# Conditioned attention with residual, then a conditioned GRU over time

A Trainium2 kernel in raw Bass, and a series of changes to it. Each change is traced through the code, then its result is given.

The kernel adds a two-key attention (a sigmoid) to `x`, then runs a GRU over T steps in groups of `GS` = 4, with two groups per trip of the dynamic loop. Each gate owns two PSUM banks, split into two parity halves of four steps: ScalarE seeds a half with `vcond`, the PE adds the projected input (`project`) and the recurrence (`recur`) without clearing, and ScalarE reads it through Sigmoid or Tanh. VectorE forms `rh`, the new state and its fp16 parts, GpSimd splits the weights beforehand, and `x_hi`/`x_lo` hold the split input of one group at a time. Explicit semaphores order the engines. Within an engine, the Trainium skill's page "PSUM — Partial Sum Buffer" states that ScalarE's queue is strict FIFO and that matmuls start and complete in program order.

## The inputs

The reference program's inputs, by name, type and shape:

~~~text
x: float32 [64, 64, 256]
cond_1024: float32 [64, 256]
L0_cond_W_q: float32 [256, 256]
L0_cond_b_q: float32 [256]
L0_cond_W_kv: float32 [256, 512]
L0_cond_b_kv: float32 [512]
L0_cond_no_op_k: float32 [1, 16, 1, 16]
L0_cond_no_op_v: float32 [1, 16, 1, 16]
L0_cond_W_proj: float32 [256, 256]
L0_cond_b_proj: float32 [256]
L1_cond_W_z: float32 [256, 256]
L1_cond_U_z: float32 [256, 256]
L1_cond_C_z: float32 [256, 256]
L1_cond_b_z: float32 [256]
L1_cond_W_r: float32 [256, 256]
L1_cond_U_r: float32 [256, 256]
L1_cond_C_r: float32 [256, 256]
L1_cond_b_r: float32 [256]
L1_cond_W: float32 [256, 256]
L1_cond_U: float32 [256, 256]
L1_cond_C: float32 [256, 256]
L1_cond_b: float32 [256]
~~~

## The kernel

This version passes the check below.

~~~python
from contextlib import ExitStack
import concourse.bass as bass
from concourse import mybir
F32 = mybir.dt.float32
F32R = mybir.dt.float32r
F16 = mybir.dt.float16
I32 = mybir.dt.int32
BF16 = mybir.dt.bfloat16
ALU = mybir.AluOpType
ACT = mybir.ActivationFunctionType
P = 128
HEADS = 16
HALF = 8
GB = 8
TS = 16
GS = 4
BQ, NK, NV, BKV, BP, BZ, BR, BC = 0, 2, 4, 6, 10, 12, 14, 16
VECTORS = 18
H_SCALE = 2.0 ** 10
U_TOP = 2.0 ** 14
Z, R, C = 0, 1, 2
def build(nc, x, condT_vectors, consts, W_qT, W_kv, W_proj, W_z, U_z, C_z, W_r, U_r, C_r, W, U, C_, out):
    B, T, D = x.shape
    KC = D // P
    G = B // GB
    SLICES = T // TS
    PAIRS = TS // 2
    HD = D // HEADS
    assert B == 64 and KC == 2 and HD * HALF == P and GB * HEADS == P and G == 8
    with ExitStack() as ctx:
        def sb(name, shape, dt=F32):
            return ctx.enter_context(nc.sbuf_tensor(name, shape, dt))
        def sem(name):
            return ctx.enter_context(nc.semaphore(name))
        ps = ctx.enter_context(nc.psum_tensor("ps", [P, 8, 512], F32))
        cst = sb("cst", [P, P + HALF + GB])
        ident = cst[:, 0:P]
        head_mask = cst[:, P:P + HALF]
        batch_mask = cst[:, P + HALF:]
        small = sb("small", [P, KC * B + VECTORS])
        condT = small[:, 0:KC * B].rearrange("p (k b) -> p k b", k=KC)
        bias = small[:, KC * B:]
        wqT = sb("wqT", [P, 2, D])
        wkv = sb("wkv", [P, KC, 2 * D])
        wp = sb("wp", [P, KC, D])
        w_in = [sb(f"w_in{g}", [P, KC, D]) for g in range(3)]
        w_rec = [sb(f"w_rec{g}", [P, KC, D]) for g in range(3)]
        w_hi = [sb(f"w_hi{g}", [P, KC, D], F32R) for g in range(3)]
        w_lo = [sb(f"w_lo{g}", [P, KC, D], F32R) for g in range(3)]
        u_part = {g: [sb(f"u{g}_{n}", [P, KC, D], F16 if g == Z else BF16) for n in range(2 if g == Z else 3)]
                  for g in (Z, R, C)}
        w_cond = [sb(f"w_cond{g}", [P, KC, D]) for g in range(3)]
        xn = sb("xn", [P, 2, PAIRS, D])
        kv_off = sb("kv_off", [P, 4])
        dkv = sb("dkv", [P, 4, B])
        blk = sb("blk", [P, 4, B, HALF])
        dq = sb("dq", [P, KC, G, 2, GB * HALF])
        s_off = sb("s_off", [P, G])
        nproj = sb("nproj", [P, G, D])
        x_off = sb("x_off", [P, KC])
        vcond = sb("vcond", [P, 3, KC, B])
        zeros = sb("zeros", [P, 512], BF16)
        xT = sb("xT", [P, KC, T, B])
        x_hi = sb("x_hi", [P, KC, GS * B], F32R)
        x_lo = sb("x_lo", [P, KC, GS * B], F32R)
        w1 = sb("w1", [P, G, TS * GB])
        w1m = sb("w1m", [P, G, TS * GB])
        hs = sb("hs", [P, 2, KC, B])
        h16 = [sb(f"h16_{n}", [P, KC, B], F16) for n in range(2)]
        r_g = sb("r_g", [P, KC, B])
        z_g = sb("z_g", [P, KC, B])
        c_g = sb("c_g", [P, KC, B])
        rh = sb("rh", [P, KC, B])
        rh16 = [sb(f"rh16_{n}", [P, KC, B], F16) for n in range(2)]
        u_max = sb("u_max", [P, 1])
        u_top = sb("u_top", [P, 1])
        u_pow = sb("u_pow", [P, 1])
        u_scale = sb("u_scale", [P, 1])
        scale = sb("scale", [P, 1])
        unscale = sb("unscale", [P, 1])
        keep = sb("keep", [P, KC, B])
        zc = sb("zc", [P, KC, B])
        y = sb("y", [P, 2, KC, 2, B])
        small_in = sem("small_in")
        wkv_in = sem("wkv_in")
        attn_in = sem("attn_in")
        x_in = [sem(f"x_in{s}") for s in range(SLICES)]
        gate_in = [sem("gate_in_z"), sem("gate_in_r"), sem("gate_in_c")]
        uz_in = sem("uz_in")
        cond_w_in = sem("cond_w_in")
        out_done = sem("out_done")
        kv_ready = sem("kv_ready")
        pe_prep = sem("pe_prep")
        act_prep = sem("act_prep")
        dve_prep = sem("dve_prep")
        turn_ready = sem("turn_ready")
        xT_act = sem("xT_act")
        xT_dve = sem("xT_dve")
        score_ready = sem("score_ready")
        w1_ready = sem("w1_ready")
        w1m_ready = sem("w1m_ready")
        attn_ready = sem("attn_ready")
        x1_ready = sem("x1_ready")
        zeros_ready = sem("zeros_ready")
        v_ready = sem("v_ready")
        clean = sem("clean")
        seeded = [sem("seeded_z"), sem("seeded_r"), sem("seeded_c")]
        hs_ready = sem("hs_ready")
        h16_ready = [[sem(f"h16_{n}_ready{k}") for k in range(KC)] for n in range(2)]
        r_pre = [sem(f"r_pre{k}") for k in range(KC)]
        z_pre = [sem(f"z_pre{k}") for k in range(KC)]
        c_pre = [sem(f"c_pre{k}") for k in range(KC)]
        r_ready = [sem(f"r_ready{k}") for k in range(KC)]
        z_ready = sem("z_ready")
        c_ready = [sem(f"c_ready{k}") for k in range(KC)]
        rh_ready = sem("rh_ready")
        rh16_ready = [[sem(f"rh16_{n}_ready{k}") for k in range(KC)] for n in range(2)]
        projected = sem("projected")
        u_max_ready = sem("u_max_ready")
        u_top_ready = sem("u_top_ready")
        scale_ready = sem("scale_ready")
        x_hi_ready = sem("x_hi_ready")
        x_lo_ready = sem("x_lo_ready")
        split = sem("split")
        w_split = sem("w_split")
        zc_ready = [sem(f"zc_ready{k}") for k in range(KC)]
        y_ready = sem("y_ready")
        yT_ready = sem("yT_ready")
        o_ready = sem("o_ready")
        GATE_BANK = {R: 0, Z: 2, C: 4}
        YT_BANK = 6
        GROUPS = T // GS
        assert GROUPS % 2 == 0 and GROUPS >= 4
        def gate(g, m, par, v, n=1):
            at = (par * GS + v) * B
            return ps[:, GATE_BANK[g] + m, at:at + n * B]
        def gate_both(g, par, v, n=1):
            at = (par * GS + v) * B
            return ps[:, GATE_BANK[g]:GATE_BANK[g] + KC, at:at + n * B]
        def x1_of(grp, k):
            return xT[:, k, bass.ds(grp * GS, GS), :].rearrange("p t b -> p (t b)")
        def pair_of(p):
            return xT[:, :, bass.ds(2 * p, 2), :].rearrange("p k t b -> p k (t b)")
        def n_blocks(n):
            for g in range(2):
                for j in range(2):
                    yield (g, j, nproj[j * 64:(j + 1) * 64, 2 * n + g, :],
                           ps[g * 64:(g + 1) * 64, n, j * D:(j + 1) * D])
        def value(eng, v):
            return v if isinstance(v, int) else eng.snap(v)
        def groups(eng, body):
            body(0, 0, first=True)
            with eng.Fori(0, GROUPS // 2 - 1) as i:
                body(2 * i + 1, 1)
                body(2 * i + 2, 0)
            body(GROUPS - 1, 1, last=True)
        block = ctx.enter_context(nc.Block())
        @block.sync
        def _(sp):
            def weights(src, dst, arrived):
                sp.dma_start(dst[:], src.rearrange("(k p) n -> p k n", p=P)).then_inc(arrived, 16)
            def load_x(s):
                for q in range(2):
                    src = x[:, s * TS:(s + 1) * TS, :].rearrange("b (i q) d -> q b i d", q=2)[q]
                    sp.dma_start(xn[q * B:(q + 1) * B, s % 2], src).then_inc(x_in[s], 16)
            sp.dma_start(small[:], condT_vectors).then_inc(small_in, 16)
            sp.dma_start(cst[:], consts).then_inc(small_in, 16)
            weights(W_qT, wqT, attn_in)
            weights(W_proj, wp, attn_in)
            weights(U_z, w_rec[Z], uz_in)
            load_x(0)
            for g, w, u in ((R, W_r, U_r), (C, W, U)):
                weights(w, w_in[g], gate_in[g])
                weights(u, w_rec[g], gate_in[g])
            load_x(1)
            weights(W_z, w_in[Z], gate_in[Z])
            for g, w in ((R, C_r), (Z, C_z), (C, C_)):
                weights(w, w_cond[g], cond_w_in)
            for s in range(2, SLICES):
                sp.wait_ge(turn_ready, 4 * (s - 1))
                load_x(s)
            with sp.Fori(0, T // 2) as pair:
                sp.wait_ge(o_ready, pair + 1)
                for q in range(2):
                    dst = out.rearrange("b (i q) (k e) -> q b i k e", q=2, k=KC)[q][:, bass.ds(pair, 1)]
                    src = pair_of(pair)[q * B:(q + 1) * B]
                    sp.dma_start(dst.rearrange("b i k e -> b (i k) e"), src).then_inc(out_done, 16)
            sp.wait_ge(out_done, 16 * T)
        @block.tensor
        def _(pe):
            mm = nc.tensor.matmul
            pe.wait_ge(small_in, 16 * 2)
            pe.wait_ge(wkv_in, 16)
            for o in range(4):
                for k in range(KC):
                    i = mm(ps[:, o // 2, (o % 2) * B:(o % 2 + 1) * B], wkv[:, k, o * P:(o + 1) * P], condT[:, k, :],
                           start=(k == 0), stop=(k == KC - 1))
                if o % 2:
                    i.then_inc(kv_ready, 1)
            pe.wait_ge(attn_in, 16 * 2)
            pe.wait_ge(dve_prep, 3)
            for k in range(KC):
                for j in range(2):
                    for n in range(2):
                        i = mm(ps[:, 4 + 2 * k + j, n * 256:(n + 1) * 256], wqT[:, j, k * P:(k + 1) * P],
                               blk[:, j, n * B // 2:(n + 1) * B // 2, :], start=True, stop=True)
                    i.then_inc(pe_prep, 1)
            pe.wait_ge(dve_prep, 5)
            for n in range(G // 2):
                for j in range(2):
                    i = mm(ps[:, n, j * D:(j + 1) * D], blk[:, 2 + j, 2 * n * GB:2 * (n + 1) * GB, :],
                           wp[:, j, :], start=True, stop=True)
                i.then_inc(pe_prep, 1)
            def offsets():
                for m in range(KC):
                    for j in range(2):
                        mm(ps[:, 7, m:m + 1], wp[:, j, m * P:(m + 1) * P], bias[:, NV + j:NV + j + 1],
                           start=(j == 0), stop=(j == 1))
                for g in range(G):
                    for j in range(2):
                        i = mm(ps[j * 64:(j + 1) * 64, 7, 8 + g:9 + g], blk[:, j, g * GB:(g + 1) * GB, :],
                               bias[:, BQ + j:BQ + j + 1], start=True, stop=True)
                i.then_inc(pe_prep, 1)
            def v_products():
                pe.wait_ge(cond_w_in, 16 * 3)
                for g in range(3):
                    for m in range(KC):
                        for k in range(KC):
                            i = mm(ps[:, 0, (g * KC + m) * B:(g * KC + m + 1) * B],
                                   w_cond[g][:, k, m * P:(m + 1) * P], condT[:, k, :],
                                   start=(k == 0), stop=(k == KC - 1))
                i.then_inc(pe_prep, 1)
            def turn(s, half):
                pe.wait_ge(x_in[s], 32)
                for q in (2 * half, 2 * half + 1):
                    if q == 0 and s == 0:
                        pe.wait_ge(act_prep, 3)
                    elif q % 2 == 0:
                        pe.wait_ge(xT_act, 2 * s + half)
                    elif 2 * s + half:
                        pe.wait_ge(xT_dve, 2 * s + half)
                    for k in range(KC):
                        for p in range(2):
                            i = nc.tensor.transpose(
                                ps[:, q % 2, k * 256 + p * P:k * 256 + (p + 1) * P],
                                xn[:, s % 2, 2 * q + p, k * P:(k + 1) * P], ident)
                    i.then_inc(turn_ready, 1)
            def set_bits(bank):
                mm(ps[:, bank, :], zeros[:, 0:P], zeros[:], start=True, stop=True).then_inc(clean, 1)
            pe.wait_ge(dve_prep, 6)
            offsets()
            turn(0, 0)
            turn(0, 1)
            pe.wait_ge(dve_prep, 8)
            pe.wait_ge(zeros_ready, 1)
            for s in range(SLICES):
                pe.wait_ge(xT_act, 2 * s + 2)
                pe.wait_ge(xT_dve, 2 * s + 2)
                if s:
                    pe.wait_ge(w1_ready, G * s)
                for g in range(G):
                    for k in range(KC):
                        i = mm(ps[:, 2 + g // 4, (g % 4) * P:(g % 4 + 1) * P], dq[:, k, g],
                               xT[:, k, s * TS:(s + 1) * TS, g * GB:(g + 1) * GB],
                               start=(k == 0), stop=(k == KC - 1))
                    if g % 4 == 3:
                        i.then_inc(score_ready, 1)
                if s == SLICES - 1:
                    v_products()
                    set_bits(1)
                for gh in range(2):
                    if s < SLICES - 1:
                        turn(s + 1, gh)
                    pe.wait_ge(w1m_ready, 2 * s + gh + 1)
                    if gh and s == SLICES - 1:
                        set_bits(2)
                        set_bits(3)
                    for m in range(KC):
                        if gh == 0 and m == 0 and s:
                            pe.wait_ge(x1_ready, 4 * s)
                        bank = ps[:, 4 + gh * 2 + m].rearrange("p (t c) -> p t c", c=4 * GB)
                        for gl in range(4):
                            i = mm(bank[:, :, gl * GB:(gl + 1) * GB],
                                   nproj[:, gh * 4 + gl, m * P:(m + 1) * P], w1m[:, gh * 4 + gl],
                                   start=True, stop=True)
                        i.then_inc(attn_ready, 1)
            pe.wait_ge(v_ready, 1)
            set_bits(0)
            pe.wait_ge(x1_ready, 4 * (SLICES - 1) + 2)
            set_bits(4)
            set_bits(5)
            def add(dst, lhsT, rhs):
                return mm(dst, lhsT, rhs, start=False, stop=False, skip_group_check=True)
            PASSES = [(m, k, n) for ns in ((0, 1), (2,)) for m in range(KC) for k in range(KC) for n in ns]
            def project(g, which, par):
                for m, k, n in PASSES[which]:
                    w, xp = ((w_hi, x_hi), (w_lo, x_hi), (w_hi, x_lo))[n]
                    i = add(gate(g, m, par, 0, GS), w[g][:, k, m * P:(m + 1) * P], xp[:, k])
                if g == C and which.stop == len(PASSES):
                    i.then_inc(projected, 1)
            def recur(g, par, v, n, blocks, parts, ready, one_more, done=None):
                for m in range(KC):
                    for k in blocks:
                        if m == 0:
                            pe.wait_ge(ready[n][k], one_more)
                        for w in range(len(u_part[g]) - n):
                            i = add(gate(g, m, par, v), u_part[g][w][:, k, m * P:(m + 1) * P], parts[n][:, k])
                    if done:
                        i.then_inc(done[m], 1)
            WHILE_RH = [None, slice(0, 1), slice(2, 3), slice(6, 8)]
            WHILE_H = [((R, slice(0, 8)),),
                       ((R, slice(8, 12)), (C, slice(1, 2)), (Z, slice(0, 3))),
                       ((Z, slice(3, 8)), (C, slice(3, 6))),
                       ((Z, slice(8, 12)), (C, slice(8, 12)))]
            def group(grp, par, first=False, last=False):
                for v in range(GS):
                    one_more = value(pe, GS * grp + v + 1)
                    recur(R, par, v, 0, (0,), h16, h16_ready, one_more)
                    if v == 1 and not last:
                        pe.wait_ge(seeded[Z], grp + 2)
                    recur(Z, par, v, 0, (0,), h16, h16_ready, one_more)
                    recur(R, par, v, 0, (1,), h16, h16_ready, one_more)
                    recur(R, par, v, 1, (0, 1), h16, h16_ready, one_more, r_pre)
                    recur(Z, par, v, 0, (1,), h16, h16_ready, one_more)
                    recur(Z, par, v, 1, (0, 1), h16, h16_ready, one_more, z_pre)
                    if not (first and v < 2):
                        pair = 2 * grp + v // 2 - 1
                        if v % 2 == 0:
                            pe.wait_ge(y_ready, 2 * pair + 2)
                            if not first:
                                pe.wait_ge(o_ready, pair)
                        i = nc.tensor.transpose(ps[:, YT_BANK, (v % 2) * P:(v % 2 + 1) * P],
                                                y[:, (v // 2 + 1) % 2, v % 2].rearrange("p t b -> p (t b)"), ident)
                        if v % 2:
                            i.then_inc(yT_ready, 1)
                    if first and v == 0:
                        pe.wait_ge(seeded[C], 2)
                        project(C, slice(0, len(PASSES)), 0)
                    if WHILE_RH[v] and not last:
                        project(C, WHILE_RH[v], 1 - par)
                    recur(C, par, v, 0, (0,), rh16, rh16_ready, one_more)
                    recur(C, par, v, 0, (1,), rh16, rh16_ready, one_more)
                    recur(C, par, v, 1, (0, 1), rh16, rh16_ready, one_more, c_pre)
                    if not last:
                        for g, which in WHILE_H[v]:
                            if v == 0:
                                pe.wait_ge(seeded[g], grp + 2)
                                pe.wait_ge(x_hi_ready, KC * (grp + 2))
                            if v == 1 and g == R:
                                pe.wait_ge(x_lo_ready, KC * (grp + 2))
                            if g == Z:
                                pe.wait_ge(z_ready, one_more)
                            if g == C:
                                pe.wait_ge(c_ready[PASSES[which][-1][0]], one_more)
                            project(g, which, 1 - par)
            pe.wait_ge(x_lo_ready, KC)
            pe.wait_ge(w_split, 6)
            for g in (Z, R):
                pe.wait_ge(seeded[g], 1)
                project(g, slice(0, len(PASSES)), 0)
            groups(pe, group)
            pe.wait_ge(y_ready, T)
            pe.wait_ge(o_ready, T // 2 - 1)
            for k in range(KC):
                i = nc.tensor.transpose(ps[:, YT_BANK, k * P:(k + 1) * P],
                                        y[:, 1, k].rearrange("p t b -> p (t b)"), ident)
            i.then_inc(yT_ready, 1)
        @block.scalar
        def _(act):
            act.dma_start(wkv[:], W_kv.rearrange("(k p) n -> p k n", p=P)).then_inc(wkv_in, 16)
            nc.scalar.preload_act_table(ACT.Sigmoid)
            act.wait_ge(pe_prep, 2)
            nc.scalar.copy(dq[:, 0, :, 0, :], ps[:, 4].rearrange("p (g n) -> p g n", g=G))
            nc.scalar.copy(dq[:, 0, :, 1, :], ps[:, 5].rearrange("p (g n) -> p g n", g=G)).then_inc(act_prep, 1)
            for n in range(2):
                act.wait_ge(pe_prep, 5 + n)
                for g, j, dst, src in n_blocks(n):
                    i = nc.scalar.copy(dst, src)
                i.then_inc(act_prep, 1)
            def turned(s):
                for q in (0, 2):
                    act.wait_ge(turn_ready, 4 * s + q + 1)
                    nc.scalar.copy(
                        xT[:, :, bass.ds(s * TS + 4 * q, 4), :].rearrange("p k t b -> p k (t b)"),
                        ps[:, 0].rearrange("p (k n) -> p k n", k=KC)).then_inc(xT_act, 1)
            def softmax(s, gh):
                for g in range(4 * gh, 4 * gh + 4):
                    if g % 4 == 0:
                        act.wait_ge(score_ready, 2 * s + g // 4 + 1)
                    nc.scalar.activation(w1[:, g], ps[:, 2 + g // 4, (g % 4) * P:(g % 4 + 1) * P],
                                         ACT.Sigmoid, bias=s_off[:, g:g + 1]).then_inc(w1_ready, 1)
            def round_x1(grp, k):
                nc.scalar.copy(x_hi[:, k], x1_of(grp, k)).then_inc(x_hi_ready, 1)
            turned(0)
            act.wait_ge(dve_prep, 9)
            with act.Fori(0, SLICES - 1) as s:
                softmax(s, 0)
                softmax(s, 1)
                turned(s + 1)
            act.wait_ge(x1_ready, 4)
            for k in range(KC):
                round_x1(0, k)
            softmax(SLICES - 1, 0)
            softmax(SLICES - 1, 1)
            def seed(g, par):
                nc.scalar.copy(
                    gate_both(g, par, 0, GS).rearrange("p k (t b) -> p k t b", t=GS),
                    vcond[:, g].rearrange("p k (u b) -> p k u b", u=1).broadcast_to([P, KC, GS, B])
                ).then_inc(seeded[g], 1)
            act.wait_ge(v_ready, 2)
            for g, banks in ((Z, 3), (R, 4), (C, 6)):
                act.wait_ge(clean, banks)
                seed(g, 0)
            seed(C, 1)
            def copy_pair(pair):
                act.wait_ge(yT_ready, pair + 1)
                nc.scalar.copy(pair_of(pair), ps[:, YT_BANK, 0:D].rearrange("p (k e) -> p k e", k=KC)
                               ).then_inc(o_ready, 1)
            def group(grp, par, first=False, last=False):
                for v in range(GS):
                    one_more = value(act, GS * grp + v + 1)
                    if v == 0 and not last:
                        if not first:
                            act.wait_ge(projected, grp + 1)
                            seed(C, 1 - par)
                            round_x1(grp + 1, 0)
                    for m in range(KC):
                        act.wait_ge(r_pre[m], one_more)
                        nc.scalar.activation(r_g[:, m], gate(R, m, par, v), ACT.Sigmoid,
                                             scale=1 / H_SCALE).then_inc(r_ready[m], 1)
                    if v == 0 and not last:
                        seed(R, 1 - par)
                    act.wait_ge(z_pre[KC - 1], one_more)
                    nc.scalar.activation(z_g[:], gate_both(Z, par, v), ACT.Sigmoid,
                                         scale=unscale[:, 0:1]).then_inc(z_ready, 1)
                    if v == 0 and not last:
                        if first:
                            act.wait_ge(projected, 1)
                            round_x1(1, 0)
                        round_x1(grp + 1, 1)
                    for m in range(KC):
                        act.wait_ge(c_pre[m], one_more)
                        nc.scalar.activation(c_g[:, m], gate(C, m, par, v), ACT.Tanh,
                                             scale=1 / H_SCALE).then_inc(c_ready[m], 1)
                    if v == 0 and not last:
                        seed(Z, 1 - par)
                    if v % 2 and not (first and v < 2):
                        copy_pair(2 * grp + v // 2 - 1)
            groups(act, group)
            copy_pair(T // 2 - 1)
        @block.vector
        def _(dve):
            def per_column(v, n):
                return v.rearrange("p (c u) -> p c u", u=1).broadcast_to([P, v.shape[1], n])
            nc.vector.memset(zeros[:], 0.0).then_inc(zeros_ready, 1)
            nc.vector.memset(hs[:, 1], 0.0).then_inc(hs_ready, 1)
            for k in range(KC):
                for n in range(2):
                    nc.vector.memset(h16[n][:, k], 0.0).then_inc(h16_ready[n][k], 1)
            dve.wait_ge(small_in, 16 * 2)
            nc.vector.tensor_tensor(kv_off[:], bias[:, BKV:BKV + 4], bias[:, NK:NK + 4],
                                    ALU.subtract).then_inc(dve_prep, 1)
            dve.wait_ge(dve_prep, 1)
            for n, rows in enumerate((slice(0, 2), slice(2, 4))):
                dve.wait_ge(kv_ready, n + 1)
                nc.vector.tensor_tensor(dkv[:, rows], ps[:, n, 0:2 * B].rearrange("p (o b) -> p o b", o=2),
                                        per_column(kv_off[:, rows], B), ALU.add).then_inc(dve_prep, 1)
                dve.wait_ge(dve_prep, 2 + 2 * n)
                for o in (2 * n, 2 * n + 1):
                    i = nc.vector.tensor_tensor(
                        blk[:, o], per_column(dkv[:, o], HALF),
                        head_mask.rearrange("p (u h) -> p u h", u=1).broadcast_to([P, B, HALF]), ALU.mult)
                i.then_inc(dve_prep, 1)
            dve.wait_ge(uz_in, 16)
            nc.vector.tensor_reduce(u_max[:], w_rec[Z][:].rearrange("p k n -> p (k n)"), mybir.AxisListType.X,
                                    ALU.max, apply_absolute_value=True).then_inc(u_max_ready, 1)
            dve.wait_ge(pe_prep, 4)
            for j in range(2):
                i = nc.vector.tensor_copy(dq[:, 1, :, j, :], ps[:, 6 + j].rearrange("p (g n) -> p g n", g=G))
            i.then_inc(dve_prep, 1)
            dve.wait_ge(u_top_ready, 1)
            nc.vector.tensor_scalar(u_pow[:].bitcast(I32), u_top[:].bitcast(I32), 0x7F800000, None,
                                    ALU.bitwise_and).then_inc(scale_ready, 1)
            dve.wait_ge(scale_ready, 1)
            nc.vector.tensor_scalar(unscale[:], u_pow[:], 2.0 ** -40, 1 / (U_TOP * H_SCALE),
                                    ALU.max, ALU.mult).then_inc(scale_ready, 1)
            dve.wait_ge(scale_ready, 2)
            nc.vector.reciprocal(scale[:], unscale[:]).then_inc(scale_ready, 1)
            dve.wait_ge(scale_ready, 3)
            nc.vector.tensor_scalar(u_scale[:], scale[:], 1 / H_SCALE, None, ALU.mult).then_inc(scale_ready, 1)
            for n in range(2):
                dve.wait_ge(pe_prep, 7 + n)
                for g, j, dst, src in n_blocks(2 + n):
                    i = nc.vector.tensor_copy(dst, src)
                i.then_inc(dve_prep, 1)
            def turned(s, q):
                dve.wait_ge(turn_ready, 4 * s + q + 1)
                nc.vector.tensor_copy(
                    xT[:, :, bass.ds(s * TS + 4 * q, 4), :].rearrange("p k t b -> p k (t b)"),
                    ps[:, 1].rearrange("p (k n) -> p k n", k=KC)).then_inc(xT_dve, 1)
            def mask(s, gh):
                dve.wait_ge(w1_ready, G * s + 4 * gh + 4)
                nc.vector.tensor_tensor(
                    w1m[:, 4 * gh:4 * gh + 4].rearrange("p g (t b) -> p (g t) b", b=GB),
                    w1[:, 4 * gh:4 * gh + 4].rearrange("p g (t b) -> p (g t) b", b=GB),
                    batch_mask.rearrange("p (u b) -> p u b", u=1).broadcast_to([P, 4 * TS, GB]),
                    ALU.mult).then_inc(w1m_ready, 1)
            def block_of(s, gh, m):
                return slice(None), m, bass.ds(s * TS, TS), slice(4 * GB * gh, 4 * GB * (gh + 1))
            def residual(s):
                for gh in range(2):
                    for m in range(KC):
                        dve.wait_ge(attn_ready, 4 * s + 2 * gh + m + 1)
                        cols = xT[block_of(s, gh, m)]
                        nc.vector.scalar_tensor_tensor(
                            out=cols, in0=ps[:, 4 + 2 * gh + m].rearrange("p (t c) -> p t c", t=TS),
                            scalar=x_off[:, m:m + 1], in1=cols,
                            op0=ALU.add, op1=ALU.add).then_inc(x1_ready, 1)
            def rest_of_x1(grp, k):
                dve.wait_ge(x_hi_ready, KC * grp + k + 1)
                nc.vector.tensor_tensor(x_lo[:, k], x1_of(grp, k), x_hi[:, k].bitcast(F32),
                                        ALU.subtract).then_inc(x_lo_ready, 1)
            for q in (1, 3):
                turned(0, q)
            dve.wait_ge(pe_prep, 9)
            nc.vector.tensor_copy(s_off[:], ps[:, 7, 8:8 + G])
            nc.vector.tensor_tensor(x_off[:], ps[:, 7, 0:KC], bias[:, BP:BP + KC],
                                    ALU.add).then_inc(dve_prep, 1)
            dve.wait_ge(dve_prep, 9)
            with dve.Fori(0, SLICES - 1) as s:
                for gh in range(2):
                    mask(s, gh)
                    turned(s + 1, 2 * gh + 1)
                residual(s)
            for gh in range(2):
                mask(SLICES - 1, gh)
            for k in range(KC):
                rest_of_x1(0, k)
            dve.wait_ge(pe_prep, 10)
            nc.vector.tensor_tensor(
                vcond[:].rearrange("p g k b -> p (g k) b"),
                ps[:, 0, 0:6 * B].rearrange("p (o b) -> p o b", o=6),
                per_column(bias[:, BZ:BZ + 6], B), ALU.add).then_inc(v_ready, 1)
            dve.wait_ge(v_ready, 1)
            for g in range(3):
                i = nc.vector.tensor_scalar(vcond[:, g], vcond[:, g],
                                            scale[:, 0:1] if g == Z else H_SCALE, None, ALU.mult)
            i.then_inc(v_ready, 1)
            residual(SLICES - 1)
            def in_parts(whole, a, b, op, whole_ready, parts, parts_ready, count, before=None):
                for k in range(KC):
                    dve.wait_ge(*((zc_ready[k], before) if a is zc else (r_ready[k], count)))
                    if k == KC - 1:
                        nc.vector.tensor_tensor(whole, a[:], b, op).then_inc(whole_ready, 1)
                    nc.vector.tensor_tensor(parts[0][:, k], a[:, k], b[:, k], op).then_inc(parts_ready[0][k], 1)
                for k in range(KC):
                    dve.wait_ge(whole_ready if k == 0 else parts_ready[0][k], count)
                    nc.vector.tensor_tensor(parts[1][:, k], whole[:, k], parts[0][:, k],
                                            ALU.subtract).then_inc(parts_ready[1][k], 1)
            def group(grp, par, first=False, last=False):
                for v in range(GS):
                    t = GS * grp + v
                    one_more, two_more = value(dve, t + 1), value(dve, t + 2)
                    now, prev = hs[:, v % 2], hs[:, (v + 1) % 2]
                    in_parts(rh[:], r_g, prev, ALU.mult, rh_ready, rh16, rh16_ready, one_more)
                    if v == 0 and not last:
                        rest_of_x1(grp + 1, 0)
                    dve.wait_ge(z_ready, one_more)
                    nc.vector.scalar_tensor_tensor(out=keep[:], in0=z_g[:], scalar=1.0, in1=prev,
                                                   op0=ALU.subtract, op1=ALU.mult)
                    for k in range(KC):
                        dve.wait_ge(c_ready[k], one_more)
                        nc.vector.scalar_tensor_tensor(out=zc[:, k], in0=z_g[:, k], scalar=H_SCALE, in1=c_g[:, k],
                                                       op0=ALU.mult, op1=ALU.mult).then_inc(zc_ready[k], 1)
                    in_parts(now, zc, keep[:], ALU.subtract, hs_ready, h16, h16_ready, two_more, one_more)
                    slot = v // 2
                    if v % 2 == 0 and not first:
                        dve.wait_ge(yT_ready, 2 * grp + slot - 1)
                    nc.vector.scalar_tensor_tensor(
                        out=y[:, slot, :, v % 2], in0=now, scalar=1 / H_SCALE,
                        in1=xT[:, :, bass.ds(t, 1), :].rearrange("p k t b -> p k (t b)"),
                        op0=ALU.mult, op1=ALU.add).then_inc(y_ready, 1)
                    if v == 0 and not last:
                        rest_of_x1(grp + 1, 1)
            groups(dve, group)
        @block.gpsimd
        def _(pool):
            tt, copy = nc.gpsimd.tensor_tensor, nc.gpsimd.tensor_copy
            done = [0]
            def after(i):
                i.then_inc(split, 1)
                done[0] += 1
                pool.wait_ge(split, done[0])
            pool.wait_ge(u_max_ready, 1)
            nc.gpsimd.partition_all_reduce(u_top[:], u_max[:], P, bass.bass_isa.ReduceOp.max
                                           ).then_inc(u_top_ready, 1)
            for g in (R, C, Z):
                pool.wait_ge(gate_in[g], 16 if g == Z else 16 * 2)
                if g == Z:
                    pool.wait_ge(scale_ready, 4)
                    nc.gpsimd.tensor_scalar(w_rec[g][:], w_rec[g][:], u_scale[:, 0:1], None, ALU.mult)
                after(nc.gpsimd.tensor_scalar(w_in[g][:], w_in[g][:], scale[:, 0:1] if g == Z else H_SCALE,
                                              None, ALU.mult))
                after(copy(w_hi[g][:], w_in[g][:]))
                tt(w_lo[g][:], w_in[g][:], w_hi[g][:].bitcast(F32), ALU.subtract).then_inc(w_split, 1)
                for part in u_part[g][:-1]:
                    after(copy(part[:], w_rec[g][:]))
                    if part is u_part[Z][0]:
                        tt(u_part[g][-1][:], w_rec[g][:], part[:], ALU.subtract).then_inc(w_split, 1)
                    else:
                        after(tt(w_rec[g][:], w_rec[g][:], part[:], ALU.subtract))
                if g != Z:
                    copy(u_part[g][-1][:], w_rec[g][:]).then_inc(w_split, 1)
_VECTORS = ["L0_cond_b_q", "L0_cond_no_op_k", "L0_cond_no_op_v", "L0_cond_b_kv", "L0_cond_b_proj",
            "L1_cond_b_z", "L1_cond_b_r", "L1_cond_b"]
_MATRICES = ["L0_cond_W_kv", "L0_cond_W_proj", "L1_cond_W_z", "L1_cond_U_z", "L1_cond_C_z",
             "L1_cond_W_r", "L1_cond_U_r", "L1_cond_C_r", "L1_cond_W", "L1_cond_U", "L1_cond_C"]
def kernel(**inputs):
    import numpy as np
    import concourse.bacc as bacc
    from concourse.bass_utils import run_bass_kernel_spmd
    nc = bacc.Bacc("TRN2", target_bir_lowering=False, num_devices=1)
    arrays, args = {}, []
    def give(name, a):
        a = np.ascontiguousarray(a)
        arrays[name] = a
        args.append(nc.dram_tensor(name, a.shape, mybir.dt.from_np(a.dtype), kind="ExternalInput").ap())
    x, cond = np.asarray(inputs["x"]), np.asarray(inputs["cond_1024"])
    give("in_x", x)
    blocks = [cond[:, k * P:(k + 1) * P].T for k in range(cond.shape[1] // P)]
    blocks += [np.asarray(inputs[name]).reshape(-1, P).T for name in _VECTORS]
    give("in_cond_vectors", np.concatenate(blocks, axis=1))
    p = np.arange(P)
    give("in_consts", np.concatenate([np.eye(P), p[:, None] // 16 == np.arange(HALF),
                                      p[:, None] // HALF % GB == np.arange(GB)], axis=1).astype(np.float32))
    give("in_W_qT", np.asarray(inputs["L0_cond_W_q"]).T)
    for name in _MATRICES:
        give("in_" + name, np.asarray(inputs[name]))
    args.append(nc.dram_tensor("out_0", x.shape, F32, kind="ExternalOutput").ap())
    build(nc, *args)
    r = run_bass_kernel_spmd(nc, [arrays], core_ids=[0])
    return r.results[0]["out_0"]
~~~

## The check

Each version is built for the chip and then run in the instruction-level simulator with its race detector on. The run must end, and the outputs must be finite and agree with the reference within bounds. A version can fail by a data race (a PSUM bank conflict among them), a semaphore race, a deadlock, NaN or inf, wrong values, a read of memory that it has not written, or a refusal by the build. The simulator fills memory that was never written with NaN and refuses most reads of bytes that still belong to an earlier tile.

## Change 1, to the kernel above

~~~diff
--- before.py
+++ after.py
@@ -115,7 +115,7 @@
         c_ready = [sem(f"c_ready{k}") for k in range(KC)]
         rh_ready = sem("rh_ready")
         rh16_ready = [[sem(f"rh16_{n}_ready{k}") for k in range(KC)] for n in range(2)]
-        projected = sem("projected")
+        x_used = sem("x_used")
         u_max_ready = sem("u_max_ready")
         u_top_ready = sem("u_top_ready")
         scale_ready = sem("scale_ready")
@@ -296,8 +296,7 @@
                 for m, k, n in PASSES[which]:
                     w, xp = ((w_hi, x_hi), (w_lo, x_hi), (w_hi, x_lo))[n]
                     i = add(gate(g, m, par, 0, GS), w[g][:, k, m * P:(m + 1) * P], xp[:, k])
-                if g == C and which.stop == len(PASSES):
-                    i.then_inc(projected, 1)
+                return i
             def recur(g, par, v, n, blocks, parts, ready, one_more, done=None):
                 for m in range(KC):
                     for k in blocks:
@@ -307,14 +306,16 @@
                             i = add(gate(g, m, par, v), u_part[g][w][:, k, m * P:(m + 1) * P], parts[n][:, k])
                     if done:
                         i.then_inc(done[m], 1)
-            WHILE_RH = [None, slice(0, 1), slice(2, 3), slice(6, 8)]
+            WHILE_RH = [None, slice(0, 1), slice(5, 6), slice(10, 12)]
             WHILE_H = [((R, slice(0, 8)),),
-                       ((R, slice(8, 12)), (C, slice(1, 2)), (Z, slice(0, 3))),
-                       ((Z, slice(3, 8)), (C, slice(3, 6))),
-                       ((Z, slice(8, 12)), (C, slice(8, 12)))]
+                       ((R, slice(8, 12)), (C, slice(1, 5))),
+                       ((Z, slice(0, 4)), (C, slice(6, 10))),
+                       ((Z, slice(4, 12)),)]
             def group(grp, par, first=False, last=False):
                 for v in range(GS):
                     one_more = value(pe, GS * grp + v + 1)
+                    if v == 0:
+                        pe.wait_ge(seeded[R], grp + 2)
                     recur(R, par, v, 0, (0,), h16, h16_ready, one_more)
                     if v == 1 and not last:
                         pe.wait_ge(seeded[Z], grp + 2)
@@ -335,7 +336,7 @@
                             i.then_inc(yT_ready, 1)
                     if first and v == 0:
                         pe.wait_ge(seeded[C], 2)
-                        project(C, slice(0, len(PASSES)), 0)
+                        project(C, slice(0, len(PASSES)), 0).then_inc(x_used, 1)
                     if WHILE_RH[v] and not last:
                         project(C, WHILE_RH[v], 1 - par)
                     recur(C, par, v, 0, (0,), rh16, rh16_ready, one_more)
@@ -344,19 +345,20 @@
                     if not last:
                         for g, which in WHILE_H[v]:
                             if v == 0:
-                                pe.wait_ge(seeded[g], grp + 2)
                                 pe.wait_ge(x_hi_ready, KC * (grp + 2))
                             if v == 1 and g == R:
                                 pe.wait_ge(x_lo_ready, KC * (grp + 2))
                             if g == Z:
                                 pe.wait_ge(z_ready, one_more)
                             if g == C:
-                                pe.wait_ge(c_ready[PASSES[which][-1][0]], one_more)
-                            project(g, which, 1 - par)
+                                pe.wait_ge(c_ready[max(m for m, k, n in PASSES[which])], one_more)
+                            i = project(g, which, 1 - par)
+                        if v == GS - 1:
+                            i.then_inc(x_used, 1)
             pe.wait_ge(x_lo_ready, KC)
             pe.wait_ge(w_split, 6)
             for g in (Z, R):
-                pe.wait_ge(seeded[g], 1)
+                pe.wait_ge(seeded[g], 1 if g == Z else 2)
                 project(g, slice(0, len(PASSES)), 0)
             groups(pe, group)
             pe.wait_ge(y_ready, T)
@@ -411,7 +413,8 @@
             for g, banks in ((Z, 3), (R, 4), (C, 6)):
                 act.wait_ge(clean, banks)
                 seed(g, 0)
-            seed(C, 1)
+                if g != Z:
+                    seed(g, 1)
             def copy_pair(pair):
                 act.wait_ge(yT_ready, pair + 1)
                 nc.scalar.copy(pair_of(pair), ps[:, YT_BANK, 0:D].rearrange("p (k e) -> p k e", k=KC)
@@ -419,31 +422,33 @@
             def group(grp, par, first=False, last=False):
                 for v in range(GS):
                     one_more = value(act, GS * grp + v + 1)
-                    if v == 0 and not last:
-                        if not first:
-                            act.wait_ge(projected, grp + 1)
-                            seed(C, 1 - par)
-                            round_x1(grp + 1, 0)
+                    if v == 0 and not (first or last):
+                        act.wait_ge(x_used, grp + 1)
+                        for k in range(KC):
+                            round_x1(grp + 1, k)
                     for m in range(KC):
                         act.wait_ge(r_pre[m], one_more)
                         nc.scalar.activation(r_g[:, m], gate(R, m, par, v), ACT.Sigmoid,
                                              scale=1 / H_SCALE).then_inc(r_ready[m], 1)
-                    if v == 0 and not last:
-                        seed(R, 1 - par)
                     act.wait_ge(z_pre[KC - 1], one_more)
                     nc.scalar.activation(z_g[:], gate_both(Z, par, v), ACT.Sigmoid,
                                          scale=unscale[:, 0:1]).then_inc(z_ready, 1)
-                    if v == 0 and not last:
-                        if first:
-                            act.wait_ge(projected, 1)
-                            round_x1(1, 0)
-                        round_x1(grp + 1, 1)
+                    if v == GS - 1 and not last:
+                        act.wait_ge(r_ready[KC - 1], one_more)
+                        seed(R, par)
+                    if first and v == 0:
+                        act.wait_ge(x_used, 1)
+                        for k in range(KC):
+                            round_x1(1, k)
                     for m in range(KC):
                         act.wait_ge(c_pre[m], one_more)
                         nc.scalar.activation(c_g[:, m], gate(C, m, par, v), ACT.Tanh,
                                              scale=1 / H_SCALE).then_inc(c_ready[m], 1)
                     if v == 0 and not last:
                         seed(Z, 1 - par)
+                    if v == GS - 1 and not last:
+                        act.wait_ge(c_ready[KC - 1], one_more)
+                        seed(C, par)
                     if v % 2 and not (first and v < 2):
                         copy_pair(2 * grp + v // 2 - 1)
             groups(act, group)
~~~

The change seeds the R and C gates for `par` at the end of each group but the last, reorders the C and Z projection passes, and replaces `projected` with `x_used`. Two things are to be checked: whether `x_used` reaches each awaited count only after the last PE reads of `x_hi` and `x_lo`, and whether every `seed(g, par)` falls between the last read of those columns and their next accumulation.

The first group's full C projection carries `.then_inc(x_used, 1)` and follows the Z and R projections before the loop, so it ends all reads for group 0. Every group but the last adds one on the final matmul of `(Z, slice(4, 12))` at step 3, behind R's 0:8 and 8:12 and C's 0:1, 1:5, 5:6, 6:10 and 10:12. Matmuls complete in order, so the count 1 + grp on entering group grp, which `act.wait_ge(x_used, grp + 1)` asks for, covers every read. `x_lo` is rewritten only after `x_hi_ready`.

`seed(R, par)` and `seed(C, par)` wait for step 3's `r_ready[KC - 1]` and `c_ready[KC - 1]`, the last reads of their columns. Two early R seeds plus one per earlier group give grp + 2, awaited before `recur(R, ...)` and hence before `project(R, ...)`.

`seed(C, par)` lies ahead of the next group's `r_g` sigmoids on ScalarE's FIFO. `recur(C, ...)` needs `rh16` made from those, and C's projection follows at step 1. Z keeps its `seeded[Z]` wait at step 1, before its projection at step 2.

Verdict: it passes the check.

Result: the version passed the check.

## Change 2, on top of change 1

~~~diff
--- before.py
+++ after.py
@@ -292,8 +292,13 @@
             def add(dst, lhsT, rhs):
                 return mm(dst, lhsT, rhs, start=False, stop=False, skip_group_check=True)
             PASSES = [(m, k, n) for ns in ((0, 1), (2,)) for m in range(KC) for k in range(KC) for n in ns]
+            C_PASSES = [(1, 0, 0), (1, 0, 1), (0, 0, 0), (0, 0, 1), (0, 0, 2), (1, 0, 2),
+                        (1, 1, 0), (0, 1, 0), (0, 1, 1), (0, 1, 2), (1, 1, 1), (1, 1, 2)]
+            assert sorted(C_PASSES) == sorted(PASSES)
+            def passes(g, which):
+                return (C_PASSES if g == C else PASSES)[which]
             def project(g, which, par):
-                for m, k, n in PASSES[which]:
+                for m, k, n in passes(g, which):
                     w, xp = ((w_hi, x_hi), (w_lo, x_hi), (w_hi, x_lo))[n]
                     i = add(gate(g, m, par, 0, GS), w[g][:, k, m * P:(m + 1) * P], xp[:, k])
                 return i
@@ -306,16 +311,14 @@
                             i = add(gate(g, m, par, v), u_part[g][w][:, k, m * P:(m + 1) * P], parts[n][:, k])
                     if done:
                         i.then_inc(done[m], 1)
-            WHILE_RH = [None, slice(0, 1), slice(5, 6), slice(10, 12)]
+            WHILE_RH = [None, slice(0, 2), slice(5, 7), slice(10, 12)]
             WHILE_H = [((R, slice(0, 8)),),
-                       ((R, slice(8, 12)), (C, slice(1, 5))),
-                       ((Z, slice(0, 4)), (C, slice(6, 10))),
-                       ((Z, slice(4, 12)),)]
+                       ((R, slice(8, 12)), (Z, slice(0, 1)), (C, slice(2, 5))),
+                       ((Z, slice(1, 6)), (C, slice(7, 10))),
+                       ((Z, slice(6, 12)),)]
             def group(grp, par, first=False, last=False):
                 for v in range(GS):
                     one_more = value(pe, GS * grp + v + 1)
-                    if v == 0:
-                        pe.wait_ge(seeded[R], grp + 2)
                     recur(R, par, v, 0, (0,), h16, h16_ready, one_more)
                     if v == 1 and not last:
                         pe.wait_ge(seeded[Z], grp + 2)
@@ -334,8 +337,9 @@
                                                 y[:, (v // 2 + 1) % 2, v % 2].rearrange("p t b -> p (t b)"), ident)
                         if v % 2:
                             i.then_inc(yT_ready, 1)
+                    if v == 0:
+                        pe.wait_ge(seeded[C], grp + 2)
                     if first and v == 0:
-                        pe.wait_ge(seeded[C], 2)
                         project(C, slice(0, len(PASSES)), 0).then_inc(x_used, 1)
                     if WHILE_RH[v] and not last:
                         project(C, WHILE_RH[v], 1 - par)
@@ -345,13 +349,14 @@
                     if not last:
                         for g, which in WHILE_H[v]:
                             if v == 0:
+                                pe.wait_ge(seeded[g], grp + 2)
                                 pe.wait_ge(x_hi_ready, KC * (grp + 2))
                             if v == 1 and g == R:
                                 pe.wait_ge(x_lo_ready, KC * (grp + 2))
                             if g == Z:
                                 pe.wait_ge(z_ready, one_more)
                             if g == C:
-                                pe.wait_ge(c_ready[max(m for m, k, n in PASSES[which])], one_more)
+                                pe.wait_ge(c_ready[max(m for m, k, n in passes(g, which))], one_more)
                             i = project(g, which, 1 - par)
                         if v == GS - 1:
                             i.then_inc(x_used, 1)
@@ -424,12 +429,13 @@
                     one_more = value(act, GS * grp + v + 1)
                     if v == 0 and not (first or last):
                         act.wait_ge(x_used, grp + 1)
-                        for k in range(KC):
-                            round_x1(grp + 1, k)
+                        round_x1(grp + 1, 0)
                     for m in range(KC):
                         act.wait_ge(r_pre[m], one_more)
                         nc.scalar.activation(r_g[:, m], gate(R, m, par, v), ACT.Sigmoid,
                                              scale=1 / H_SCALE).then_inc(r_ready[m], 1)
+                    if v == 0 and not (first or last):
+                        round_x1(grp + 1, 1)
                     act.wait_ge(z_pre[KC - 1], one_more)
                     nc.scalar.activation(z_g[:], gate_both(Z, par, v), ACT.Sigmoid,
                                          scale=unscale[:, 0:1]).then_inc(z_ready, 1)
~~~

The change gives the C gate its own pass order `C_PASSES`, redistributes the slices, and moves the `seeded` waits and one `round_x1`. Two things are to be checked: whether `recur(R, ...)` at `v == 0` stays ordered after `seed(R, par)` of the previous group, and whether each slice of `C_PASSES` runs once, after its `x_lo` is ready and the Tanh reads of its bank have ended.

At step 3 of group grp - 1, `seed(R, par)` stands ahead of both Tanh instructions on ScalarE's FIFO. Tanh raises `c_ready`, VectorE then makes `zc` and `h16`, and the first `recur(R, ...)` of group grp waits for `h16_ready[0][0]` at 4·grp + 1, which is one memset plus 4·grp steps. The seed has ended by then. `project(R, slice(0, 8), ...)` also waits for `seeded[R]` at grp + 2, and 2 + grp seeds supply it.

C's slices 0:2, 2:5, 5:7, 7:10 and 10:12 cover the 12 entries once. Entries 0 and 1 read only `x_hi`, awaited at step 0; the first n = 2 entry is index 4, behind R's 8:12 and its `x_lo_ready` wait.

Slices 2:5 and 7:10 hold only m = 0 and wait for this step's `c_ready[0]`. The other three hold only m = 1 and run before the step's own C recurrence, after `h16_ready[0][1]`, which follows the previous Tanh of m = 1. The `seeded[C]` wait at grp + 2 finds the two early seeds in group 0; later it needs the seed behind the previous group's last Tanh, whose PE inputs are already issued.

Verdict: it passes the check.

Result: the version passed the check.

## Change 3, on top of change 2

~~~diff
--- before.py
+++ after.py
@@ -347,9 +347,10 @@
                     recur(C, par, v, 0, (1,), rh16, rh16_ready, one_more)
                     recur(C, par, v, 1, (0, 1), rh16, rh16_ready, one_more, c_pre)
                     if not last:
+                        if v == GS - 1:
+                            pe.wait_ge(seeded[R], grp + 3)
                         for g, which in WHILE_H[v]:
                             if v == 0:
-                                pe.wait_ge(seeded[g], grp + 2)
                                 pe.wait_ge(x_hi_ready, KC * (grp + 2))
                             if v == 1 and g == R:
                                 pe.wait_ge(x_lo_ready, KC * (grp + 2))
~~~

The change replaces the PE's `seeded[g]` wait at `v == 0` with a wait for `seeded[R]` at `grp + 3` when `v == GS - 1`. Two things are to be checked: whether `seed(R, par)` brings `seeded[R]` to `grp + 3` without needing anything the PE issues after that wait, and whether `project(R, ...)` at `v == 0` finds its columns seeded in every group, the first included.

At step 3 ScalarE runs the two `r_g` sigmoids and `z_g`, waits for its own `r_ready[KC - 1]` and issues `seed(R, par)`. These need `r_pre` and `z_pre` of step 3, which the PE raises in `recur` calls ahead of the new wait. The group's earlier demand, `act.wait_ge(x_used, grp + 1)` at step 0, is met by the increment closing group grp - 1, and by the first C projection in group 0. The next `x_used` wait comes after the seed. Two seeds before the loop plus one in each of groups 0 to grp make grp + 3, so the PE is released without issuing anything further.

`project(R, slice(0, 8), ...)` in group grp ≥ 1 follows, in PE program order, the previous group's wait at (grp - 1) + 3 = grp + 2. The seed of group grp - 1 supplies that value and fills the half that group grp projects into.

Group 0 projects into parity 1. The line `pe.wait_ge(seeded[g], 1 if g == Z else 2)` before the loop already demands both R seeds, and the second is `seed(g, 1)`. The last group has neither the new wait nor a projection.

Verdict: it passes the check.

Result: the version passed the check.

## Change 4, on top of change 1

~~~diff
--- before.py
+++ after.py
@@ -336,7 +336,7 @@
                             i.then_inc(yT_ready, 1)
                     if first and v == 0:
                         pe.wait_ge(seeded[C], 2)
-                        project(C, slice(0, len(PASSES)), 0).then_inc(x_used, 1)
+                        project(C, slice(0, len(PASSES)), 0)
                     if WHILE_RH[v] and not last:
                         project(C, WHILE_RH[v], 1 - par)
                     recur(C, par, v, 0, (0,), rh16, rh16_ready, one_more)
~~~

The change drops the `x_used` increment from the first group's `project(C, ...)`, leaving only the one at `v == GS - 1`. Two things are to be checked: whether `act.wait_ge(x_used, 1)` in the first group can be met before the PE needs the `x_hi` written after it, and whether the later `x_used` waits at `grp + 1` match the increments made by then.

In step 0 of the first group ScalarE runs two `r_g` sigmoids and `z_g`, then stops at `act.wait_ge(x_used, 1)`. The only remaining `then_inc(x_used, 1)` is on the PE under `if v == GS - 1:`, at step 3. The PE finishes the C recurrence of step 0, since of ScalarE's results in this step `rh16` needs only `r_g`, and meets `pe.wait_ge(x_hi_ready, KC * (grp + 2))`, asking for 4. The count is 2, from the two roundings of group 0.

The third and fourth increments are `round_x1(1, k)`, directly behind ScalarE's wait. So ScalarE needs step 3 of the PE, and the PE cannot leave step 0 without ScalarE. VectorE joins them in `rest_of_x1(1, 0)`, which wants `x_hi_ready` at 3. The Tanh of step 0 never issues either, so no state for step 1 is made, and the run cannot end.

The later waits are wrong too. Group grp asks for grp + 1, while one increment in each of groups 0 to grp - 1 gives only grp; group 1 would want 2 and find 1. That fault is not reached, because the wait in group 0 comes earlier on ScalarE's queue.

Verdict: it deadlocks.

Result: the version deadlocked.

~~~text
DeadlockException: Deadlock detected!
simulate(): machine quiescent with 57 timeline(s) still parked — deadlock:
  core 0 I-1818: parked on SemWait { wait: SyncWait { sync_type: semaphore, id: 152, ant_name: Some("x_used"), wait_mode: sem_ge_imm, wait_value: Some(1), wait_reg: None }, receive_overhead_ns: 8 }
  core 0 I-1819: parked on DeviceAcquire { device: Engine { engine: Activation, component: WAIT_STAGE }, role: OTHER, parts: DeviceParts { mask: 65535, mode: 0 } }
  core 0 I-1821: parked on DeviceAcquire { device: Engine { engine: Activation, component: WAIT_STAGE }, role: OTHER, parts: DeviceParts { mask: 65535, mode: 0 } }
  core 0 I-1823: parked on DeviceAcquire { device: Engine { engine: Activation, component: WAIT_STAGE }, role: OTHER, parts: DeviceParts { mask: 65535, mode: 0 } }
[cut]
~~~

## Change 5, on top of change 1

~~~diff
--- before.py
+++ after.py
@@ -314,8 +314,6 @@
             def group(grp, par, first=False, last=False):
                 for v in range(GS):
                     one_more = value(pe, GS * grp + v + 1)
-                    if v == 0:
-                        pe.wait_ge(seeded[R], grp + 2)
                     recur(R, par, v, 0, (0,), h16, h16_ready, one_more)
                     if v == 1 and not last:
                         pe.wait_ge(seeded[Z], grp + 2)
@@ -334,8 +332,9 @@
                                                 y[:, (v // 2 + 1) % 2, v % 2].rearrange("p t b -> p (t b)"), ident)
                         if v % 2:
                             i.then_inc(yT_ready, 1)
+                    if v == 0:
+                        pe.wait_ge(seeded[C], grp + 2)
                     if first and v == 0:
-                        pe.wait_ge(seeded[C], 2)
                         project(C, slice(0, len(PASSES)), 0).then_inc(x_used, 1)
                     if WHILE_RH[v] and not last:
                         project(C, WHILE_RH[v], 1 - par)
~~~

The change removes the PE's `seeded[R]` wait at the head of each group and makes the `seeded[C]` wait, at `grp + 2`, apply to every group. Two things are to be checked: whether `recur(R, ...)` at `v == 0` remains ordered after the previous group's `seed(R, par)`, and whether `seeded[C]` reaches `grp + 2` in every group, the last included, without waiting on later PE work.

At step 3 of group grp - 1 ScalarE's queue holds `z_g`, `seed(R, par)`, two Tanh instructions and `seed(C, par)`, in that order. `recur(R, ...)` of the next step 0 waits for `h16_ready[0][0]` at 4·grp + 1, which VectorE raises after `c_ready[0]` of that last step. The Tanh raising it is behind the R seed on a strict FIFO, so the PE enters banks 0 and 1 after the seed has ended. This covers the whole bank, although the two touch different parity halves. `project(R, slice(0, 8), ...)`, which adds onto the seeded half, comes still later and behind the `seeded[C]` wait.

`seeded[C]` has 2 increments before the loop and one per group that is not the last, so group grp finds 2 + grp. In the last group, number GROUPS - 1, all GROUPS - 1 earlier groups have seeded, so its demand is supplied too.

Each of those seeds needs `c_ready[KC - 1]`, hence `c_pre` of step 3, raised by `recur(C, ...)` in the earlier group. ScalarE's `copy_pair` and next `x_used` wait stand behind the seed, so no later PE work is involved.

Verdict: it passes the check.

Result: the version passed the check.

## Change 6, to the kernel above

~~~diff
--- before.py
+++ after.py
@@ -356,7 +356,7 @@
             pe.wait_ge(x_lo_ready, KC)
             pe.wait_ge(w_split, 6)
             for g in (Z, R):
-                pe.wait_ge(seeded[g], 1)
+                pe.wait_ge(seeded[g], 1 if g == Z else 2)
                 project(g, slice(0, len(PASSES)), 0)
             groups(pe, group)
             pe.wait_ge(y_ready, T)
@@ -411,7 +411,8 @@
             for g, banks in ((Z, 3), (R, 4), (C, 6)):
                 act.wait_ge(clean, banks)
                 seed(g, 0)
-            seed(C, 1)
+                if g != Z:
+                    seed(g, 1)
             def copy_pair(pair):
                 act.wait_ge(yT_ready, pair + 1)
                 nc.scalar.copy(pair_of(pair), ps[:, YT_BANK, 0:D].rearrange("p (k e) -> p k e", k=KC)
~~~

The change seeds both parities of the R gate before the loop and makes the PE wait for two R seeds before its first R projection. Two things are to be checked: whether `project(R, ...)` at `v == 0` stays ordered after that group's `seed(R, 1 - par)` with `seeded[R]` one higher, and whether the extra `seed(R, 1)` stays clear of PE accesses to the R banks.

`seeded[R]` is 2 before the loop and grows by one in each group but the last, so this group's `seed(R, 1 - par)` brings it to grp + 3. The PE's `pe.wait_ge(seeded[g], grp + 2)` at step 0 is therefore met one seed early and no longer orders that seed. The next line does: `pe.wait_ge(x_hi_ready, KC * (grp + 2))`. The count is 2 before the loop plus 2 in each group but the last, so it needs `round_x1(grp + 1, 1)` of this very group. In the first group and in the others, ScalarE issues that rounding after `seed(R, 1 - par)` and `z_g`, and its queue is strict FIFO. `project(R, ...)` follows the seed.

The extra `seed(R, 1)` writes columns 256 to 511 of banks 0 and 1 after `act.wait_ge(clean, 4)`, which counts `set_bits` of banks 1, 2, 3 and 0. The PE's next access there is the first `project(R, ...)`, and it now waits for both seeds.

Group 0 seeds the same half again from the same `vcond`, so the value is unchanged. ScalarE reaches that copy through `r_pre` at 1, raised after the PE saw 2, and nothing has accumulated there in between.

Verdict: it passes the check.

Result: the version passed the check.
